# A change to a kernel

A Trainium2 kernel in raw Bass. Each change is traced through the code before it is run; then its result is given, and at the end why.

## The inputs

The reference program's inputs, by name, type and shape:

~~~text
x: float32 [8, 64, 256, 256]
L0_conv_gn_w: float32 [64]
L0_conv_gn_b: float32 [64]
L0_conv_gate_w: float32 [64, 64]
L0_conv_gate_b: float32 [64]
L0_conv_upd_w: float32 [64, 64]
L0_conv_upd_b: float32 [64]
L1_conv_norm1_w: float32 [64]
L1_conv_norm1_b: float32 [64]
L1_conv_fgn1_w: float32 [64, 2, 3, 3]
L1_conv_fgn1_b: float32 [64]
L1_conv_fgn2_w: float32 [1152, 64, 1, 1]
L1_conv_fgn2_b: float32 [1152]
L1_conv_norm2_w: float32 [64]
L1_conv_norm2_b: float32 [64]
L1_conv_ffn1_w: float32 [128, 64, 1, 1]
L1_conv_ffn1_b: float32 [128]
L1_conv_ffn2_w: float32 [64, 128, 1, 1]
L1_conv_ffn2_b: float32 [64]
~~~

## The kernel

This version passes the check below. Parts that the changes do not touch are left out, as marked.

~~~python
import numpy as np
import concourse.bass as bass
from concourse import mybir
from contextlib import ExitStack
FP32 = mybir.dt.float32
BF16 = mybir.dt.bfloat16
I32 = mybir.dt.int32
ALU = mybir.AluOpType
ACT = mybir.ActivationFunctionType
AX = mybir.AxisListType
C = 64
S = 256
HW = S * S
P = 128
KW = S // 2 + 1
GROUPS = 8
TAPS = 9
PW = KW + 2
TILE = 170
TILES = 20
CHUNK = TILE * TILES
CHUNKS = -(-S * PW // CHUNK)
FLAT_OUT = CHUNK * CHUNKS
HALO = 2 * PW + 2
# ... lines 25 to 27 left out
BLK = 512
BLKS = SPAN // BLK
NCH = S // ROWS
LNJ = SPAN // P
PI = float(np.pi)
PI_BELOW = 3.1415925
class Memory:
    def __init__(self, nc, stack):
        self.nc, self.stack = nc, stack
    def sb(self, name, shape, dt=FP32):
        return self.stack.enter_context(self.nc.sbuf_tensor(name, shape, dt))
    def ps(self, name, shape):
        return self.stack.enter_context(self.nc.psum_tensor(name, shape, FP32))
# ... lines 41 to 44 left out
def group_norm_statistics(nc, x_pairs, n_pairs, cst, d_scale, d_shift):
    span = 4096
    chunks = n_pairs * HW // span
    per = span // BLK
    with ExitStack() as stack:
# ... lines 50 to 60 left out
        shift = m.sb("st_shift", [P, n_pairs])
        eps = m.sb("st_eps", [P, 1])
        ps_mean = m.ps("st_ps_mean", [P, n_pairs])
        ps_var = m.ps("st_ps_var", [P, n_pairs])
        loaded = m.sems("st_loaded")
        counted = m.sems("st_counted")
        consts = m.sem("st_consts")
# ... lines 68 to 72 left out
        with nc.Block() as block:
            @block.sync
            def _(sp):
                sp.dma_start(group_avg[:, :], cst["group_avg"]).then_inc(consts, 16)
                for half in range(2):
                    rows = slice(half * C, half * C + C)
                    sp.dma_start(wb[rows, 0:1], cst["gn_w"]).then_inc(consts, 16)
                    sp.dma_start(wb[rows, 1:2], cst["gn_b"]).then_inc(consts, 16)
                with sp.Fori(0, n_pairs) as a:
                    with sp.Fori(0, HW // span // 2) as i:
                        for s in range(2):
                            sp.wait_ge(counted[s], a * (HW // span // 2) + (i + 1))
                            sp.dma_start(x_in[s][:, :], view[a, i * 2 + s, :, :]).then_inc(loaded[s], 16)
                sp.wait_ge(result_ready, 2)
                sp.dma_start(d_scale, scale[:, :]).then_inc(stored, 16)
                sp.dma_start(d_shift, shift[:, :]).then_inc(stored, 16)
                sp.wait_ge(stored, 32)
            @block.vector
            def _(dve):
                n = [0]
                def link(ins):
                    n[0] += 1
                    ins.then_inc(step, 1)
# ... lines 96 to 99 left out
                with dve.Fori(0, chunks // 2) as i:
                    for s in range(2):
                        dve.wait_ge(loaded[s], i * 16 + 16)
                        for k in range(per):
                            ins = dve.bn_stats(stats[:, bass.ds(i * (2 * per) + (s * per + k), 1), :],
                                               x_in[s][:, k * BLK:(k + 1) * BLK])
                        ins.then_inc(counted[s], 1)
# ... lines 107 to 109 left out
                for a in range(n_pairs):
                    ins = dve.bn_aggr(mv[:, a, :], stats[:, a * each:(a + 1) * each, :])
                link(ins)
# ... lines 113 to 117 left out
                link(dve.tensor_tensor(std[:, :], std[:, :], std[:, :], ALU.mult))
# ... lines 119 to 121 left out
                link(dve.tensor_scalar(scale[:, :], scale[:, :], wb[:, 0:1], None, ALU.mult))
                link(dve.tensor_tensor(shift[:, :], mean_g[:, :], scale[:, :], ALU.mult))
                dve.tensor_scalar(shift[:, :], shift[:, :], -1.0, wb[:, 1:2], ALU.mult, ALU.add).then_inc(result_ready, 2)
# ... lines 125 to 132 left out
            def _(act):
                act.wait_ge(std_ready, 1)
                act.wait_ge(var_ready, 1)
                act.activation(std[:, :], ps_var[:, :], ACT.Sqrt, bias=eps[:, 0:1]).then_inc(std_ready, 1)
def load_layer_norm_constants(eng, cst, center, var_pack, spread, sem):
    eng.dma_start(center[:, :], cst["center"]).then_inc(sem, 16)
    eng.dma_start(var_pack[:, :, :], cst["var_pack"]).then_inc(sem, 16)
    eng.dma_start(spread[:, :, :], cst["spread"]).then_inc(sem, 16)
def gated_scan_layer(nc, x_pairs, n_pairs, cst, d_scale, d_shift, d_y, d_xn):
    with ExitStack() as stack:
# ... lines 143 to 163 left out
        bias = m.sb("sc_bias", [P, 2])
        neg_bias = m.sb("sc_neg_bias", [P, 1])
        scale, shift = m.sb("sc_scale", [P, n_pairs]), m.sb("sc_shift", [P, n_pairs])
# ... lines 167 to 169 left out
        ps_gate = [m.ps(f"sc_ps_gate{i}", [P, BLK]) for i in range(2)]
        ps_upd = [m.ps(f"sc_ps_upd{i}", [P, BLK]) for i in range(2)]
        ps_center = [m.ps(f"sc_ps_center{i}", [P, BLK]) for i in range(2)]
        ps_var = m.ps("sc_ps_var", [P, BLK])
        ps_spread = m.ps("sc_ps_spread", [P, BLK])
        consts, zeroed, made = m.sem("sc_consts"), m.sem("sc_zeroed"), m.sem("sc_made")
# ... lines 176 to 185 left out
        def schedule(eng, start_pair, front, middle, back):
            with eng.Fori(0, n_pairs) as a:
                k0 = a * NCH
                start_pair(a)
                front(a, 0, 0, k0, a * half)
                front(a, 1, 1, k0 + 1, a * half)
                middle(a, 0, 0, k0, a * half)
                with eng.Fori(1, half) as i:
                    for s in range(2):
                        front(a, i * 2 + s, s, k0 + i * 2 + s, a * half + i)
                        back(a, i * 2 + (s - 2), s, k0 + i * 2 + (s - 2), a * half + i - 1)
                        middle(a, i * 2 + (s - 1), 1 - s, k0 + i * 2 + (s - 1),
                               a * half + i - (1 - s))
                back(a, NCH - 2, 0, k0 + NCH - 2, a * half + half - 1)
                middle(a, NCH - 1, 1, k0 + NCH - 1, a * half + half - 1)
                back(a, NCH - 1, 1, k0 + NCH - 1, a * half + half - 1)
        def nothing(*_):
            pass
        cols = lambda t, b: t[:, b * BLK:(b + 1) * BLK]
        row = lambda t, r: t[:, r * S:(r + 1) * S]
# ... lines 206 to 209 left out
        with nc.Block() as block:
            @block.sync
            def _(sp):
                load_layer_norm_constants(sp, cst, center, var_pack, spread, consts)
                sp.dma_start(scale[:, :], d_scale).then_inc(consts, 16)
                sp.dma_start(shift[:, :], d_shift).then_inc(consts, 16)
                sp.wait_ge(zeroed, 1)
                for h in range(2):
                    r = slice(h * C, h * C + C)
                    sp.dma_start(w_raw[r, 0, r], cst["gate_wT"]).then_inc(consts, 16)
                    sp.dma_start(w_raw[r, 1, r], cst["upd_wT"]).then_inc(consts, 16)
                    sp.dma_start(b_raw[r, :], cst["gate_upd_b"]).then_inc(consts, 16)
                    sp.dma_start(ln_wb[r, 0:1], cst["norm1_w"]).then_inc(consts, 16)
                    sp.dma_start(ln_wb[r, 1:2], cst["norm1_b"]).then_inc(consts, 16)
# ... lines 224 to 226 left out
                schedule(sp, nothing, front, nothing, nothing)
# ... lines 228 to 231 left out
            def _(pe):
# ... lines 233 to 236 left out
                def start_pair(a):
                    pe.wait_ge(folded, a + 1)
                    pe.wait_ge(gates_done, a * (NCH * BLKS) + 2)
                    for j in range(2):
                        ins = pe.matmul(ps_gate[0][:, j:j + 1], w_raw[:, j, :], shift_a[:, :], start=True, stop=True)
                    ins.then_inc(bias_mm, 1)
# ... lines 243 to 252 left out
                def middle(a, n, s, k, ks):
# ... lines 254 to 260 left out
                    for j in range(LNJ):
                        ins = pe.matmul(ps_var[0:2 * LNJ, 0:P], var_pack[:, j, :], square[:, j * P:(j + 1) * P],
                                        start=(j == 0), stop=(j == LNJ - 1))
                    ins.then_inc(var_mm, 1)
                def back(a, n, s, k, ks):
                    pe.wait_ge(rstd_done, k + 2)
                    per = BLK // P
                    for b in range(BLKS):
                        pe.wait_ge(normed, k * BLKS + (b + 1))
                        for j in range(per):
                            ins = pe.matmul(ps_spread[:, j * P:(j + 1) * P], spread[:, b * per + j, :], rstd[:, :],
                                            start=True, stop=True)
                        ins.then_inc(spread_mm, 1)
                schedule(pe, start_pair, front, middle, back)
            @block.scalar
            def _(act):
# ... lines 277 to 283 left out
                def front(a, n, s, k, ks):
                    act.wait_ge(row_done, k * ROWS + ROWS)
                    act.wait_ge(fed, k + 1)
                    for b in range(BLKS):
                        act.wait_ge(gate_mm, k * BLKS + (b + 2))
                        act.activation(cols(gate[s], b), ps_gate[b % 2][:, :], ACT.Sigmoid, bias=bias[:, 0:1])
                        act.activation(cols(keep[s], b), ps_gate[b % 2][:, :], ACT.Sigmoid, bias=neg_bias[:, 0:1],
                                       scale=-1.0).then_inc(gates_done, 1)
                def middle(a, n, s, k, ks):
                    for b in range(BLKS):
# ... lines 294 to 297 left out
                        act.activation(cols(centered[s], b), ps_center[b % 2][:, :], ACT.Identity,
# ... lines 299 to 301 left out
                    act.activation(std[:, :], ps_var[0:2 * LNJ, 0:P], ACT.Sqrt,
                                   bias=eps[0:2 * LNJ, 0:1]).then_inc(std_done, 1)
                    act.wait_ge(y_done, k + 3)
                    act.dma_start(y_v[a, n, :, :], y[s][:, :]).then_inc(y_stored[s], 16)
                def back(a, n, s, k, ks):
                    act.wait_ge(normed, k * BLKS + (BLKS + 1))
                    act.activation(xn[s][:, :], xn[s][:, :], ACT.Identity, bias=ln_wb[:, 1:2]).then_inc(xn_done, 1)
                    act.wait_ge(xn_done, k + 1)
                    act.dma_start(xn_v[a, n, :, :], xn[s][:, :]).then_inc(xn_stored[s], 16)
                schedule(act, start_pair, front, middle, back)
            @block.gpsimd
            def _(pool):
# ... lines 314 to 317 left out
                def front(a, n, s, k, ks):
                    pool.wait_ge(scanned, k + 2)
                    pool.wait_ge(row_done, k * ROWS + 2 * ROWS)
                    pool.tensor_tensor(feed[:, :], keep[s][:, :], across[:, :], ALU.mult).then_inc(fed, 1)
# ... lines 322 to 325 left out
                schedule(pool, nothing, front, nothing, nothing)
            @block.vector
            def _(dve):
# ... lines 329 to 337 left out
                def start_pair(a):
# ... lines 339 to 343 left out
                    dve.tensor_copy(scale_a[:, :], scale[:, bass.ds(a, 1)]).then_inc(fold_step, 1)
                    dve.wait_ge(fold_step, a * 3 + 2)
                    dve.tensor_copy(shift_a[:, :], shift[:, bass.ds(a, 1)])
                    dve.tensor_scalar(w_fold[:, :, :], w_raw[:, :, :], scale_a[:, 0:1], None,
                                      ALU.mult).then_inc(folded, 1)
                    dve.wait_ge(row_done, a * (NCH * ROWS) + 2 * ROWS)
                    dve.wait_ge(y_done, a * NCH + 2)
                    dve.memset(row(down[1], ROWS - 1), 0.0).then_inc(fold_step, 1)
                    dve.wait_ge(bias_mm, a + 1)
                    dve.tensor_tensor(bias[:, :], b_raw[:, :], ps_gate[0][:, 0:2], ALU.add).then_inc(fold_step, 1)
                    dve.wait_ge(fold_step, a * 3 + 4)
                    dve.tensor_scalar(neg_bias[:, :], bias[:, 0:1], -1.0, None, ALU.mult).then_inc(bias_ready, 1)
                def front(a, n, s, k, ks):
                    for b in range(BLKS):
# ... lines 358 to 361 left out
                        dve.scalar_tensor_tensor(cols(drive, b), ps_upd[b % 2][:, :], bias[:, 1:2], cols(keep[s], b),
                                                 ALU.add, ALU.mult).then_inc(driven, 1)
                    dve.wait_ge(driven, k * BLKS + (BLKS + 2))
                    dve.wait_ge(fed, k + 2)
                    for r in range(ROWS):
                        ins = dve.tensor_tensor_scan(row(across, r), row(gate[s], r), row(drive, r), 0.0,
                                                     ALU.mult, ALU.add)
                    ins.then_inc(scanned, 1)
                def height_scan(a, n, s, k, ks):
                    dve.wait_ge(fed, k + 3)
                    dve.wait_ge(y_done, k + 1)
                    for r in range(ROWS):
                        above = row(down[1 - s], ROWS - 1) if r == 0 else row(down[s], r - 1)
                        dve.wait_ge(row_done, k * ROWS + (2 * ROWS + r))
                        dve.tensor_tensor(row_part[:, :], row(gate[s], r), above, ALU.mult).then_inc(row_mult, 1)
                        dve.wait_ge(row_mult, k * ROWS + (r + 1))
                        dve.tensor_tensor(row(down[s], r), row_part[:, :], row(feed, r), ALU.add).then_inc(row_done, 1)
# ... lines 379 to 382 left out
                def back(a, n, s, k, ks):
                    dve.wait_ge(xn_stored[s], ks * 16 + 16)
                    for b in range(BLKS):
                        dve.wait_ge(spread_mm, k * BLKS + (b + 2))
                        dve.tensor_tensor(cols(xn[s], b), cols(centered[s], b), ps_spread[:, :],
                                          ALU.mult).then_inc(normed, 1)
                with dve.Fori(0, n_pairs) as a:
# ... lines 390 to 395 left out
                    with dve.Fori(1, half) as i:
# ... lines 397 to 404 left out
def constant_tables():
# ... lines 406 to 415 left out
    part = 2.0 * np.pi * np.outer(kw, n) / S
    twice = np.where(kw == 0, 1.0, 2.0)[:, None]
    from_re = twice * np.cos(part)
    from_im = -twice * np.sin(part)
# ... lines 420 to 429 left out
    tables = {
        "forward": tiles(forward), "inverse_h": tiles(inverse_h), "inverse_w": inverse_w,
        "center": center, "var_pack": var_pack, "spread": spread, "group_avg": group_avg,
        "group_of": (q[:, None] // 2 == q[None, :C]) * 1.0, "neg_identity": -np.eye(P),
# ... lines 434 to 439 left out
def forward_spectrum(nc, d_xn, n_images, cst, d_mp):
    n_batches = n_images * C // BATCH
    with ExitStack() as stack:
# ... lines 443 to 451 left out
        mag = [m.sb(f"fs_mag{s}", [P, BATCH, 2, PW]) for s in range(2)]
        phase = [m.sb(f"fs_phase{s}", [P, BATCH, 2, PW]) for s in range(2)]
        tail = FLAT_IN - (S + 1) * PW
        zeros = m.sb("fs_zeros", [P, tail])
        tiny = m.sb("fs_tiny", [P, 2])
        ps_col = [m.ps(f"fs_ps_col{i}", [P, 2, BLK]) for i in range(2)]
        ps_spec = [m.ps(f"fs_ps_spec{i}", [P, 2, BLK]) for i in range(2)]
        consts, zeroed, border = m.sem("fs_consts"), m.sem("fs_zeroed"), m.sem("fs_border")
# ... lines 460 to 469 left out
        rows_v = d_mp[:, :, PW:PW + S * PW].rearrange("g (n l) (t p w) -> g n t p l w", l=BATCH, p=P, w=PW)
# ... lines 471 to 477 left out
        def schedule(eng, batch):
            batch(0, 0, None)
            with eng.Fori(0, n_batches // 2 - 1) as i:
                batch(i * 2 + 1, 1, (i * 2, 0, i))
                batch(i * 2 + 2, 0, (i * 2 + 1, 1, i))
            i = n_batches // 2 - 1
            batch(i * 2 + 1, 1, (i * 2, 0, i))
        last = (n_batches - 1, 1, n_batches // 2 - 1)
        with nc.Block() as block:
            @block.sync
            def _(sp):
                sp.dma_start(forward[:, :, :, :], cst["forward"]).then_inc(consts, 16)
                sp.wait_ge(zeroed, 1)
                with sp.Fori(0, n_border) as j:
                    sp.dma_start(border_v[j, :, 0:PW], zeros[0:C, 0:PW]).then_inc(border, 16)
                    sp.dma_start(border_v[j, :, (S + 1) * PW:FLAT_IN], zeros[0:C, :]).then_inc(border, 16)
                with sp.Fori(0, n_batches) as b:
# ... lines 495 to 500 left out
            def _(pe):
# ... lines 502 to 504 left out
                def along_height(b, c):
# ... lines 506 to 510 left out
                    for wt in range(2):
                        for t in range(2):
                            ins = pe.matmul(ps_col[c % 2][:, wt, 0:2 * KW],
                                            x_in[c // LOAD][:, t, c % LOAD, wt * P:wt * P + P],
                                            forward[:, t, 0, :], start=(t == 0), stop=(t == 1))
                    ins.then_inc(col_mm, 1)
                def along_width(k, c):
# ... lines 518 to 521 left out
                    for kt in range(2):
                        for wt in range(2):
                            for ri in range(2):
                                left = z[:, wt, ri * KW:ri * KW + P] if kt == 0 else mirrored[c % 2][:, wt, ri, :]
                                ins = pe.matmul(ps_spec[c % 2][:, kt, 0:2 * KW], left,
                                                forward[:, wt, 0 if ri == 0 else 1 + kt, :],
                                                start=(wt == 0 and ri == 0), stop=(wt == 1 and ri == 1))
                    ins.then_inc(spec_mm, 1)
# ... lines 530 to 534 left out
                schedule(pe, batch)
                along_width(n_batches * BATCH - 1, BATCH - 1)
            @block.scalar
            def _(act):
# ... lines 539 to 547 left out
                def copy_spectrum(k, c, s, n):
# ... lines 549 to 551 left out
                    act.activation(spec[s][:, c, :, :], ps_spec[c % 2][:, :, 0:2 * KW], ACT.Identity,
                                   bias=tiny[:, 1:2]).then_inc(spec_copied, 1)
                def polar(step, n, s, ns):
# ... lines 555 to 560 left out
                    elif step == 1:
                        act.wait_ge(summed, n + 1)
                        act.activation(work_b[:, :, :], work_a[:, :, :], ACT.Sqrt).then_inc(rooted, 1)
                    elif step == 3:
# ... lines 565 to 570 left out
                        act.activation(inner(mag[s]), work_b[:, :, :], ACT.Identity, bias=tiny[:, 0:1]).then_inc(mag_done, 1)
                    elif step == 5:
# ... lines 573 to 575 left out
                    elif step == 7:
                        act.wait_ge(mag_done, n + 1)
                        act.wait_ge(phase_done, n + 2)
                        for g, plane in enumerate((mag[s], phase[s])):
                            for t in range(2):
                                act.dma_start(rows_v[g, n, t, :, :, :], plane[:, :, t, :]).then_inc(stored[s], 16)
# ... lines 582 to 588 left out
                schedule(act, batch)
                copy_spectrum(n_batches * BATCH - 1, BATCH - 1, 1, n_batches - 1)
                for c in range(BATCH):
                    polar(c, *last)
# ... lines 593 to 595 left out
            def _(pool):
# ... lines 597 to 602 left out
                def polar(n, s):
# ... lines 604 to 606 left out
                    pool.tensor_tensor(work_a[:, :, :], work_a[:, :, :], re_im(s)[1], ALU.mult).then_inc(ratio, 1)
                with pool.Fori(0, n_batches // 2) as i:
# ... lines 609 to 611 left out
            def _(dve):
# ... lines 613 to 615 left out
                def mirror(k, c):
                    dve.wait_ge(col_copied, k + 3)
                    dve.wait_ge(spec_mm, k + 1)
                    for ri in range(2):
                        first = ri * KW
                        ins = dve.tensor_copy(mirrored[c % 2][:, :, ri, :],
                                              by_col[c % 2][:, :, first + 1:first + KW][:, :, ::-1])
                    ins.then_inc(col_mirrored, 1)
                def polar(step, n, s, ns):
# ... lines 625 to 632 left out
                        dve.scalar_tensor_tensor(work_a[:, :, :], work_c[:, :, :], 1e-18, work_b[:, :, :],
                                                 ALU.max, ALU.add).then_inc(divisor, 1)
                    elif step == 3:
                        dve.wait_ge(divisor, n + 1)
                        dve.tensor_scalar(work_c[:, :, :], re, 0.0, PI, ALU.is_lt, ALU.mult).then_inc(half_turn, 1)
                        dve.wait_ge(half_turn, n * 2 + 1)
                        c_int = work_c[:, :, :].bitcast(I32)
                        dve.scalar_tensor_tensor(c_int, im.bitcast(I32), SIGN, c_int,
                                                 ALU.bitwise_and, ALU.bitwise_or).then_inc(half_turn, 1)
                    elif step == 6:
                        dve.wait_ge(angle, n + 1)
                        b_int = work_b[:, :, :].bitcast(I32)
                        dve.scalar_tensor_tensor(b_int, re.bitcast(I32), SIGN, b_int,
                                                 ALU.bitwise_and, ALU.bitwise_xor).then_inc(signed, 1)
                        dve.wait_ge(signed, n + 1)
                        dve.wait_ge(half_turn, n * 2 + 2)
                        dve.wait_ge(stored[s], ns * 64 + 16)
                        dve.scalar_tensor_tensor(inner(phase[s]), work_b[:, :, :], 2.0, work_c[:, :, :],
                                                 ALU.mult, ALU.add).then_inc(phase_done, 1)
                def batch(n, s, former):
                    for c in range(BATCH):
                        mirror(n * BATCH + c, c)
                        if former:
                            polar(c, *former)
                schedule(dve, batch)
                for c in range(BATCH):
                    polar(c, *last)
def dynamic_filter(nc, d_mp, n_images, cst, d_f):
# ... lines 661 to 667 stand in the diff
        hidden = m.sb("df_hidden", [C + 1, 2 * CHUNK])
        sums = m.sb("df_sums", [P, 2, 2 * CHUNK])
        turned = m.sb("df_turned", [P, CHUNK])
        terms = [m.sb(f"df_terms{t}", [P, 2, TAPS, TILE]) for t in range(2)]
        partial = [m.sb(f"df_partial{t}", [P, 2, 4, TILE]) for t in range(2)]
# ... lines 673 to 686 stand in the diff
        logit_mm, max_done, shifted = m.sem("df_logit_mm"), m.sem("df_max_done"), m.sem("df_shifted")
        exped, window_used, halved = m.sem("df_exped"), m.sem("df_window_used"), m.sem("df_halved")
        sum_step, sum_done = m.sem("df_sum_step"), m.sem("df_sum_done")
        log_taken, log_seen, inverted = m.sem("df_log_taken"), m.sem("df_log_seen"), m.sem("df_inverted")
        divided, filtered, quarter_step = m.sem("df_divided"), m.sem("df_filtered"), m.sem("df_quarter_step")
        trig_done, result_done, stored = m.sem("df_trig_done"), m.sem("df_result_done"), m.sem("df_stored")
# ... lines 693 to 711 stand in the diff
            chunk(N - 1, False, True)
            for seg in range(len(segments)):
                between(N - 1, seg)
        def nothing(*_):
            pass
# ... lines 717 to 723 stand in the diff
                sp.dma_start(filter_w[C:C + 1, :, :], cst["fgn2_bT"]).then_inc(consts, 16)
                sp.dma_start(neg_identity32[:, :], cst["neg_identity"]).then_inc(consts, 16)
                sp.sem_inc(stored, 16)
                def load(n):
                    sp.wait_ge(loaded, n * 32)
                    for g in range(2):
                        sp.dma_start(plane[g * C:g * C + C, bass.ds(n % 3 * WIN, WIN)],
                                     d_mp[g, bass.ds(n // CHUNKS * C, C), bass.ds(n % CHUNKS * CHUNK, WIN)]
                                     ).then_inc(loaded, 16)
                def store(n):
                    sp.wait_ge(result_done, n + 2)
                    sp.wait_ge(stored, n * 32 + 16)
                    for g in range(2):
                        sp.dma_start(d_f[g, bass.ds(n // CHUNKS * C, C), bass.ds(n % CHUNKS * CHUNK, CHUNK)],
                                     turned[g * C:g * C + C, :]).then_inc(stored, 16)
                for n in range(3):
                    load(n)
                sp.wait_ge(window_used, TILES + 2)
                load(3)
                with sp.Fori(1, N - 3) as n:
                    sp.wait_ge(window_used, n * TILES + (TILES + 2))
                    load(n + 3)
                    store(n - 1)
                with sp.Fori(N - 3, N + 1) as n:
                    store(n - 1)
# ... lines 749 to 768 stand in the diff
                                        filter_w[:, tap, :], hidden[:, bass.ds(n % 2 * CHUNK + at(it, t), TILE)],
                                        start=(tap % 3 == 0), stop=False, skip_group_check=True)
                    ins.then_inc(logit_mm, 1)
                    if not last:
                        convolve(n + 1, it, t)
                    pe.wait_ge(max_done, T + 1)
                    for b in range(3):
                        ins = pe.matmul(ps_logit[t][:, b, 0:T3], neg_identity[:, :],
# ... lines 777 to 783 stand in the diff
            @block.scalar
# ... lines 785 to 808 stand in the diff
                        w = sums[:, 0, bass.ds(base, CHUNK)]
                        act.wait_ge(sum_done, n * TILES + (TILES + 2))
                        act.activation(w, w, ACT.Ln).then_inc(log_taken, 1)
                        act.wait_ge(log_taken, n + 1)
                        act.sem_inc(log_seen, 1)
                        act.activation(w, w, ACT.Exp, scale=-1.0).then_inc(inverted, 1)
                    elif seg == 2:
                        theta = sums[C:P, 1, bass.ds(base, CHUNK)]
                        act.wait_ge(filtered, n + 1)
                        act.wait_ge(stored, n * 32 + 16)
                        act.activation(turned[0:C, :], theta, ACT.Abs).then_inc(quarter_step, 1)
                        act.activation(turned[C:P, :], theta, ACT.Sin).then_inc(quarter_step, 1)
                        act.wait_ge(quarter_step, n * 3 + 1)
                        act.activation(turned[0:C, :], turned[0:C, :], ACT.Sin, bias=quarter[0:C, 0:1],
# ... lines 823 to 841 stand in the diff
                    pool.wait_ge(sum_done, T + 1)
                    pool.tensor_tensor(acc[:, 0, :, :], w[:, 0, 0:4, :], w[:, 0, 4:8, :], ALU.add).then_inc(sum_step, 1)
                    pool.wait_ge(sum_step, T * 3 + 1)
                    pool.wait_ge(halved, T + 1)
                    pool.tensor_tensor(acc[:, :, 0:2, :], acc[:, :, 0:2, :], acc[:, :, 2:4, :], ALU.add).then_inc(sum_step, 1)
                    pool.wait_ge(sum_step, T * 3 + 2)
                    pool.tensor_tensor(acc[:, :, 0, :], acc[:, :, 0, :], acc[:, :, 1, :], ALU.add).then_inc(sum_step, 1)
                    pool.wait_ge(result_done, n)
                    pool.wait_ge(sum_step, T * 3 + 3)
                    pool.tensor_tensor(sums[:, :, bass.ds(n % 2 * CHUNK + at(it, t), TILE)], acc[:, :, 0, :],
                                       w[:, :, 8, :], ALU.add).then_inc(sum_done, 1)
                schedule(pool, tile_step, nothing, nothing)
            @block.vector
            def _(dve):
                dve.sem_inc(window_used, 2)
# ... lines 857 to 872 stand in the diff
                    first = plane[:, bass.ds(n % 3 * WIN + at(it, t), TILE)]
                    window = bass.AP(tensor=first.tensor, offset=first.offset,
                                     ap=[list(first.ap[0]), [PW, 3], [1, 3], [1, TILE]])
                    w = terms[t]
                    dve.wait_ge(sum_done, T + 1)
                    dve.wait_ge(exped, T + 3)
                    dve.tensor_tensor(w[:, 1, :, :].rearrange("p (a b) q -> p a b q", a=3),
                                      w[:, 0, :, :].rearrange("p (a b) q -> p a b q", a=3), window,
                                      ALU.mult).then_inc(window_used, 1)
                    dve.wait_ge(window_used, T + 3)
                    dve.tensor_tensor(partial[t][:, 1, :, :], w[:, 1, 0:4, :], w[:, 1, 4:8, :], ALU.add).then_inc(halved, 1)
                def between(n, seg):
                    base = n % 2 * CHUNK
                    whole = sums[:, 1, bass.ds(base, CHUNK)]
                    if seg == 1:
                        dve.wait_ge(inverted, n + 1)
                        dve.tensor_tensor(whole, whole, sums[:, 0, bass.ds(base, CHUNK)], ALU.mult).then_inc(divided, 1)
                        theta = sums[C:P, 1, bass.ds(base, CHUNK)]
                        dve.wait_ge(divided, n + 2)
                        dve.tensor_scalar(theta, theta, PI_BELOW, -PI_BELOW, ALU.min, ALU.max).then_inc(filtered, 1)
                    elif seg == 3:
                        dve.wait_ge(trig_done, n + 1)
                        dve.tensor_tensor(turned[:, :], turned[:, :], whole, ALU.mult).then_inc(result_done, 1)
                find_max(0, 0)
                schedule(dve, tile_step, between, nothing)
def inverse_spectrum(nc, d_f, n_images, cst, d_x):
    n_batches = n_images * C // LOAD
    with ExitStack() as stack:
# ... lines 901 to 908 left out
        ps_re = m.ps("is_ps_re", [P, LOAD, S])
        ps_im = m.ps("is_ps_im", [P, LOAD, S])
        ps_x = m.ps("is_ps_x", [P, LOAD, 2, S])
        consts, loaded, stored = m.sem("is_consts"), m.sems("is_loaded"), m.sems("is_stored")
        re_mm, re_copied, fixed_step, fixed = m.sem("is_re_mm"), m.sem("is_re_copied"), m.sem("is_fixed_step"), m.sem("is_fixed")
        im_mm, im_copied, x_mm, x_copied = m.sem("is_im_mm"), m.sem("is_im_copied"), m.sem("is_x_mm"), m.sem("is_x_copied")
        f_v = d_f[:, :, 0:S * PW].rearrange("g (n l) (t p w) -> g n t p l w", l=LOAD, p=P, w=PW)
        x_v = d_x.rearrange("(n l) (t p) w -> n t p l w", l=LOAD, p=P)
        def schedule(eng, real, imaginary, image_of):
            real(0, 0, 0)
            with eng.Fori(0, n_batches // 2 - 1) as i:
                for s in range(2):
                    imaginary(i * 2 + s, s, i)
                    real(i * 2 + (s + 1), 1 - s, i + s)
                    image_of(i * 2 + s, s, i)
            i = n_batches // 2 - 1
            imaginary(i * 2, 0, i)
            real(i * 2 + 1, 1, i)
            image_of(i * 2, 0, i)
            imaginary(i * 2 + 1, 1, i)
            image_of(i * 2 + 1, 1, i)
        def nothing(*_):
            pass
        with nc.Block() as block:
            @block.sync
            def _(sp):
                sp.dma_start(inverse_h[:, :, :, :], cst["inverse_h"]).then_inc(consts, 16)
                sp.dma_start(inverse_w[:, :, :], cst["inverse_w"]).then_inc(consts, 16)
                def load(n, s, ns):
                    sp.wait_ge(im_mm, n * 2)
                    for g, part in enumerate((f_re, f_im)):
                        for t in range(2):
                            sp.dma_start(part[s][:, t, :, :], f_v[g, n, t, :, :, 0:KW]).then_inc(loaded[s], 16)
# ... lines 942 to 945 left out
                schedule(sp, load, nothing, store)
# ... lines 947 to 949 left out
            def _(pe):
                pe.sem_inc(im_mm, 4)
                pe.wait_ge(consts, 32)
                def along_height(n, s, out, tables, copied, signal):
                    for c in range(LOAD):
                        if c % 2 == 0:
                            pe.wait_ge(copied, n * 2 + (c // 2 + 1))
                        for t in range(2):
                            for ri, part in enumerate((f_re, f_im)):
                                ins = pe.matmul(out[:, c, :], part[s][:, t, c, 0:P], inverse_h[:, t, tables[ri], :],
                                                start=(t == 0 and ri == 0), stop=(t == 1 and ri == 1))
                        if c % 2:
                            ins.then_inc(signal, 1)
                def real_part(n, s, ns):
                    pe.wait_ge(loaded[s], ns * 64 + 64)
# ... lines 965 to 968 left out
                def along_width(n, s, ns):
                    for c in range(LOAD):
# ... lines 971 to 973 left out
                        for t in range(2):
                            for ri, part in enumerate((col_re, col_im)):
                                ins = pe.matmul(ps_x[:, c, t, :], part[s][:, c, t * P:t * P + P], inverse_w[:, ri, :],
                                                start=(ri == 0), stop=(ri == 1))
                        ins.then_inc(x_mm, 1)
                schedule(pe, real_part, imaginary_part, along_width)
            @block.scalar
            def _(act):
# ... lines 982 to 993 left out
                schedule(act, copy_re, copy_im, nothing)
            @block.vector
            def _(dve):
# ... lines 997 to 999 left out
                def fix(n, s, ns):
                    dve.wait_ge(re_mm, n * 2 + 2)
                    dve.tensor_copy(f_im[s][:, :, :, 0], f_re[s][:, :, :, KW - 1])
                    dve.tensor_scalar(f_re[s][:, :, :, 0], f_im[s][:, :, :, KW - 1], -1.0, None, ALU.mult).then_inc(fixed, 1)
# ... lines 1004 to 1008 left out
                schedule(dve, fix, nothing, copy_x)
def feed_forward(nc, d_y, d_x, n_pairs, cst, out_pairs):
    N = n_pairs * NCH
    with ExitStack() as stack:
# ... lines 1013 to 1019 left out
        normed = [m.sb(f"ff_normed{i}", [P, BLK]) for i in range(2)]
        hidden = [m.sb(f"ff_hidden{i}", [P, 2, BLK]) for i in range(2)]
# ... lines 1022 to 1030 left out
        ps_center = [m.ps(f"ff_ps_center{i}", [P, BLK]) for i in range(2)]
        ps_var = m.ps("ff_ps_var", [P, BLK])
        ps_spread = m.ps("ff_ps_spread", [P, BLK])
        ps_hidden = [m.ps(f"ff_ps_hidden{i}", [P, BLK]) for i in range(2)]
        ps_out = [m.ps(f"ff_ps_out{i}", [P, BLK]) for i in range(2)]
        consts, prepared, bias_mm = m.sem("ff_consts"), m.sem("ff_prepared"), m.sem("ff_bias_mm")
        loaded, stored = m.sems("ff_loaded"), m.sems("ff_stored")
# ... lines 1038 to 1042 left out
        cols = lambda t, b: t[:, b * BLK:(b + 1) * BLK]
# ... lines 1044 to 1047 left out
        def schedule(eng, opening, back, closing):
            opening(0, 0, 0)
            closing(0, 0, 0)
            with eng.Fori(0, N // 2 - 1) as i:
                for s in (1, 0):
                    k = i * 2 + (2 - s)
                    ks = i + (1 - s)
                    opening(k, s, ks)
                    back(i * 2 + (1 - s), 1 - s, i)
                    closing(k, s, ks)
            opening(N - 1, 1, N // 2 - 1)
            back(N - 2, 0, N // 2 - 1)
            closing(N - 1, 1, N // 2 - 1)
            back(N - 1, 1, N // 2 - 1)
        def nothing(*_):
            pass
        with nc.Block() as block:
            @block.sync
            def _(sp):
                load_layer_norm_constants(sp, cst, center, var_pack, spread, consts)
                sp.dma_start(w2[:, :], cst["ffn2_wT"]).then_inc(consts, 16)
                sp.dma_start(b1_raw[:, :], cst["ffn1_b"]).then_inc(consts, 16)
                for h in range(2):
                    r = slice(h * C, h * C + C)
                    sp.dma_start(w1_raw[r, :], cst["ffn1_wT"]).then_inc(consts, 16)
                    sp.dma_start(b2[r, :], cst["ffn2_b"]).then_inc(consts, 16)
                    sp.dma_start(ln_wb[r, 0:1], cst["norm2_w"]).then_inc(consts, 16)
                sp.dma_start(ln_wb[0:C, 1:2], cst["norm2_b"]).then_inc(consts, 16)
                def load(k, s, ks):
                    sp.wait_ge(added, k + 1)
                    sp.dma_start(y[s][:, :], y_v[k // NCH, k % NCH, :, :]).then_inc(loaded[s], 16)
                    sp.dma_start(x[s][:, :], x_v[k // NCH, k % NCH, :, :]).then_inc(loaded[s], 16)
                schedule(sp, load, nothing, nothing)
# ... lines 1081 to 1083 left out
            def _(pool):
                pool.sem_inc(added, 2)
                def add(k, s, ks):
                    pool.wait_ge(loaded[s], ks * 32 + 32)
                    pool.wait_ge(out_done, k * BLKS)
                    pool.tensor_tensor(x1[s][:, :], y[s][:, :], x[s][:, :], ALU.add).then_inc(added, 1)
                schedule(pool, add, nothing, nothing)
            @block.tensor
            def _(pe):
# ... lines 1093 to 1103 left out
                def variance(k, s, ks):
                    pe.wait_ge(squared, k * BLKS + (BLKS + 2))
                    pe.wait_ge(std_done, k)
                    for j in range(LNJ):
                        ins = pe.matmul(ps_var[0:2 * LNJ, 0:P], var_pack[:, j, :], square[:, j * P:(j + 1) * P],
                                        start=(j == 0), stop=(j == LNJ - 1))
                    ins.then_inc(var_mm, 1)
                def network(k, s, ks):
                    per = BLK // P
                    pe.wait_ge(rstd_done, k + 1)
                    for step in range(BLKS + 2):
                        b = step
                        if b < BLKS:
                            pe.wait_ge(norm_done, k * BLKS + (b + 1))
                            for j in range(per):
                                ins = pe.matmul(ps_spread[:, j * P:(j + 1) * P], spread[:, b * per + j, :], rstd[:, :],
                                                start=True, stop=True)
                            ins.then_inc(spread_mm, 1)
# ... lines 1122 to 1130 left out
                        if b >= 0:
                            pe.wait_ge(out_done, k * BLKS + (b + 3))
                            for i in range(2):
                                r = slice(i * C, i * C + C)
                                pe.wait_ge(gelu_done, k * (2 * BLKS) + (2 * b + i + 3))
                                pe.matmul(ps_out[b % 2][r, :], w2[:, :], hidden[b % 2][:, i, :], start=True,
                                          stop=True).then_inc(second_mm, 1)
                schedule(pe, centre, network, variance)
            @block.scalar
            def _(act):
# ... lines 1141 to 1150 left out
                def deviation(k, s, ks):
                    act.wait_ge(var_mm, k + 1)
                    act.wait_ge(rstd_done, k)
                    act.activation(std[:, :], ps_var[0:2 * LNJ, 0:P], ACT.Sqrt,
                                   bias=eps[0:2 * LNJ, 0:1]).then_inc(std_done, 1)
                def gelus(k, s, ks):
                    for b in range(BLKS):
                        for i in range(2):
                            act.wait_ge(first_mm, k * (2 * BLKS) + (2 * b + i + 4))
                            act.wait_ge(second_mm, k * (2 * BLKS) + (2 * b + i + 1))
                            act.activation(hidden[b % 2][:, i, :], ps_hidden[i][:, :], ACT.Gelu,
                                           bias=b1[:, 0:1]).then_inc(gelu_done, 1)
                    act.wait_ge(out_done, k * BLKS + 2 * BLKS)
                    act.dma_start(out_v[k // NCH, k % NCH, :, :], result[s][:, :]).then_inc(stored[s], 16)
                schedule(act, squares, gelus, deviation)
            @block.vector
            def _(dve):
# ... lines 1168 to 1173 left out
                dve.tensor_scalar(w1[:, :], w1_raw[:, :], ln_wb[:, 0:1], None, ALU.mult).then_inc(prepared, 1)
# ... lines 1175 to 1180 left out
                def norms(k, s, ks):
                    dve.wait_ge(stored[s], ks * 16 + 16)
                    for step in range(BLKS + 2):
                        b = step
                        if b < BLKS:
                            dve.wait_ge(first_mm, k * (2 * BLKS) + (2 * b + 1))
                            dve.wait_ge(spread_mm, k * BLKS + (b + 1))
                            dve.tensor_tensor(normed[b % 2][:, :], cols(centered[s], b), ps_spread[:, :],
                                              ALU.mult).then_inc(norm_done, 1)
# ... lines 1190 to 1194 left out
                schedule(dve, nothing, norms, reciprocals)
# ... lines 1196 to 1214 left out
def lay_out(inputs):
    g = {k: np.asarray(v) for k, v in inputs.items()}
    column = lambda v: v.reshape(-1, 1)
    return {
# ... lines 1219 to 1223 left out
        "fgn1_w": g["L1_conv_fgn1_w"].reshape(2 * C, TAPS),
        "fgn1_b": column(g["L1_conv_fgn1_b"]),
        "fgn2_wT": g["L1_conv_fgn2_w"].reshape(2 * C, TAPS, C).transpose(2, 1, 0),
        "fgn2_bT": g["L1_conv_fgn2_b"].reshape(1, 2 * C, TAPS).transpose(0, 2, 1),
# ... lines 1228 to 1242 left out
~~~

## The check

Each version is built for the chip and then run in the instruction-level simulator with its race detector on. The run must end, and the outputs must be finite and agree with the reference within bounds. A version can fail by a data race, a semaphore race, a deadlock, NaN or inf, wrong values, a read of memory that it has not written, or a refusal by the build. The simulator fills memory that was never written with NaN and refuses most reads of bytes that still belong to an earlier tile.

## Change 1, to the kernel above

~~~diff
--- before.py
+++ after.py
@@ -661,7 +661,9 @@
     WIN = CHUNK + HALO
     N = n_images * CHUNKS
     T3 = 3 * TILE
-    segments = [(0, 3), (3, 6), (6, 8), (8, TILES // 2)]
+    STEPS = TILES // 2
+    segments = [(0, 3), (3, 6), (6, 8), (8, STEPS)]
+    parts = [0, 8, STEPS]
     with ExitStack() as stack:
         m = Memory(nc, stack)
         plane = m.sb("df_plane", [P, 3 * WIN])
@@ -673,14 +675,14 @@
         largest = [m.sb(f"df_largest{t}", [P, TILE], BF16) for t in range(2)]
         group_of = m.sb("df_group_of", [P, C])
         conv_taps = m.sb("df_conv_taps", [P, TAPS])
-        conv_w = m.sb("df_conv_w", [P, TAPS, C])
-        conv_b = m.sb("df_conv_b", [C, 1])
+        conv_w = m.sb("df_conv_w", [P, 3, 4, 2, C])
+        conv_b = m.sb("df_conv_b", [P, 1])
         filter_w = m.sb("df_filter_w", [C + 1, TAPS, P])
         neg_identity32 = m.sb("df_neg_identity32", [P, P])
         neg_identity = m.sb("df_neg_identity", [P, P], BF16)
         quarter = m.sb("df_quarter", [P, 1])
         ps_logit = [m.ps(f"df_ps_logit{t}", [P, 3, BLK]) for t in range(2)]
-        ps_conv = [m.ps(f"df_ps_conv{t}", [P, BLK]) for t in range(2)]
+        ps_conv = m.ps("df_ps_conv", [P, BLK])
         consts, prepared, ones_set = m.sem("df_consts"), m.sem("df_prepared"), m.sem("df_ones_set")
         loaded = m.sem("df_loaded")
         conv_mm, conv_copied, activated = m.sem("df_conv_mm"), m.sem("df_conv_copied"), m.sem("df_activated")
@@ -693,19 +695,19 @@
         tile_of = lambda n, it, t: n * TILES + it * 2 + t
         at = lambda it, t: it * (2 * TILE) + t * TILE
         logits = lambda t: ps_logit[t][:, :, 0:T3]
-        def schedule(eng, tile_step, between, end_chunk):
+        def schedule(eng, tile_step, between, after):
             def chunk(n, first, last):
                 for seg, (lo, hi) in enumerate(segments):
                     final = last and seg == len(segments) - 1
                     with eng.Fori(lo, hi - final) as it:
                         for t in range(2):
-                            tile_step(n, it, t, last, False)
+                            tile_step(n, it, t, seg, last, False)
                     if final:
                         for t in range(2):
-                            tile_step(n, hi - 1, t, last, t == 1)
+                            tile_step(n, hi - 1, t, seg, last, t == 1)
+                    after(n, seg, last)
                     if not first:
                         between(n - 1, seg)
-                end_chunk(n, last)
             chunk(0, True, False)
             with eng.Fori(1, N - 1) as n:
                 chunk(n, False, False)
@@ -717,7 +719,8 @@
         with nc.Block() as block:
             @block.sync
             def _(sp):
-                sp.dma_start(conv_b[:, :], cst["fgn1_b"]).then_inc(consts, 16)
+                for h in range(2):
+                    sp.dma_start(conv_b[h * C:h * C + C, :], cst["fgn1_b"]).then_inc(consts, 16)
                 sp.dma_start(conv_taps[:, :], cst["fgn1_w"]).then_inc(consts, 16)
                 sp.dma_start(group_of[:, :], cst["group_of"]).then_inc(consts, 16)
                 sp.dma_start(filter_w[0:C, :, :], cst["fgn2_wT"]).then_inc(consts, 16)
@@ -749,20 +752,22 @@
                 sp.wait_ge(stored, N * 32 + 16)
             @block.tensor
             def _(pe):
-                pe.wait_ge(consts, 6 * 16)
+                pe.wait_ge(consts, 7 * 16)
                 pe.wait_ge(prepared, 2)
                 pe.wait_ge(ones_set, 1)
                 def convolve(n, it, t):
-                    pe.wait_ge(loaded, n * 32 + 32)
-                    pe.wait_ge(conv_copied, tile_of(n, it, t) + 1)
-                    for tap in range(TAPS):
-                        window = n % 3 * WIN + at(it, t) + (tap // 3 * PW + tap % 3)
-                        ins = pe.matmul(ps_conv[t][0:C, 0:TILE], conv_w[:, tap, :], plane[:, bass.ds(window, TILE)],
-                                        start=(tap == 0), stop=(tap == TAPS - 1))
-                    ins.then_inc(conv_mm, 1)
-                def tile_step(n, it, t, last, very_last):
+                    if t == 0:
+                        pe.wait_ge(loaded, n * 32 + 32)
+                        pe.wait_ge(conv_copied, n * STEPS * 2 + (it * 2 + 1))
+                    for shift in range(t * 6, t * 6 + 6):
+                        window = n % 3 * WIN + at(it, 0) + (shift // 4 * PW + shift % 4)
+                        ins = pe.matmul(ps_conv[:, 0:TILE], conv_w[:, shift // 4, shift % 4, :, :],
+                                        plane[:, bass.ds(window, TILE, 2)], start=(shift == 0), stop=(shift == 11))
+                    if t == 1:
+                        ins.then_inc(conv_mm, 1)
+                def tile_step(n, it, t, seg, last, very_last):
                     T = tile_of(n, it, t)
-                    pe.wait_ge(activated, n + 1)
+                    pe.wait_ge(activated, n * 2 + (1 + (seg == len(segments) - 1)))
                     pe.wait_ge(exped, T + 1)
                     for tap in range(TAPS):
                         ins = pe.matmul(ps_logit[t][:, tap // 3, tap % 3 * TILE:tap % 3 * TILE + TILE],
@@ -777,7 +782,7 @@
                                         largest[t][:, :].unsqueeze(1).to_broadcast([P, 3, TILE]),
                                         start=False, stop=True, skip_group_check=True)
                     ins.then_inc(shifted, 1)
-                with pe.Fori(0, TILES // 2) as it:
+                with pe.Fori(0, STEPS) as it:
                     for t in range(2):
                         convolve(0, it, t)
                 schedule(pe, tile_step, nothing, nothing)
@@ -785,24 +790,27 @@
             def _(act):
                 act.sem_inc(conv_copied, 2)
                 act.sem_inc(exped, 2)
-                act.wait_ge(consts, 6 * 16)
+                act.wait_ge(consts, 7 * 16)
                 act.wait_ge(prepared, 2)
-                def copy_conv(n, it, t):
-                    act.wait_ge(conv_mm, tile_of(n, it, t) + 1)
-                    act.activation(hidden[0:C, bass.ds(n % 2 * CHUNK + at(it, t), TILE)], ps_conv[t][0:C, 0:TILE],
-                                   ACT.Identity, bias=conv_b[:, 0:1]).then_inc(conv_copied, 1)
-                def activate(n):
-                    act.wait_ge(conv_copied, n * TILES + (TILES + 2))
-                    h = hidden[0:C, bass.ds(n % 2 * CHUNK, CHUNK)]
+                def copy_conv(n, it):
+                    act.wait_ge(conv_mm, n * STEPS + (it + 1))
+                    for odd in range(2):
+                        act.activation(hidden[0:C, bass.ds(n % 2 * CHUNK + (it * (2 * TILE) + odd), TILE, 2)],
+                                       ps_conv[odd * C:odd * C + C, 0:TILE],
+                                       ACT.Identity, bias=conv_b[odd * C:odd * C + C, 0:1]).then_inc(conv_copied, 1)
+                def activate(n, part):
+                    lo, hi = parts[part], parts[part + 1]
+                    act.wait_ge(conv_copied, n * STEPS * 2 + (hi * 2 + 2))
+                    h = hidden[0:C, bass.ds(n % 2 * CHUNK + lo * 2 * TILE, (hi - lo) * 2 * TILE)]
                     act.activation(h, h, ACT.Gelu).then_inc(activated, 1)
-                def tile_step(n, it, t, last, very_last):
+                def tile_step(n, it, t, seg, last, very_last):
                     T = tile_of(n, it, t)
                     act.wait_ge(sum_done, T + 1)
                     act.wait_ge(shifted, T + 1)
                     act.activation(terms[t][:, 0, :, :].rearrange("p (b c) q -> p b (c q)", b=3), logits(t),
                                    ACT.Exp).then_inc(exped, 1)
-                    if not last:
-                        copy_conv(n + 1, it, t)
+                    if not last and t:
+                        copy_conv(n + 1, it)
                 def between(n, seg):
                     base = n % 2 * CHUNK
                     if seg == 0:
@@ -823,19 +831,20 @@
                                        scale=-1.0).then_inc(quarter_step, 1)
                         act.wait_ge(quarter_step, n * 3 + 2)
                         act.activation(theta, sums[0:C, 1, bass.ds(base, CHUNK)], ACT.Copy).then_inc(trig_done, 1)
-                def end_chunk(n, last):
-                    if not last:
-                        activate(n + 1)
-                with act.Fori(0, TILES // 2) as it:
-                    for t in range(2):
-                        copy_conv(0, it, t)
-                activate(0)
-                schedule(act, tile_step, between, end_chunk)
+                def after(n, seg, last):
+                    if seg == 0:
+                        activate(n, 1)
+                    elif seg == len(segments) - 2 and not last:
+                        activate(n + 1, 0)
+                with act.Fori(0, STEPS) as it:
+                    copy_conv(0, it)
+                activate(0, 0)
+                schedule(act, tile_step, between, after)
             @block.gpsimd
             def _(pool):
                 pool.memset(hidden[C:C + 1, :], 1.0).then_inc(ones_set, 1)
                 pool.sem_inc(sum_done, 2)
-                def tile_step(n, it, t, last, very_last):
+                def tile_step(n, it, t, seg, last, very_last):
                     T = tile_of(n, it, t)
                     w, acc = terms[t], partial[t]
                     pool.wait_ge(exped, T + 3)
@@ -857,16 +866,21 @@
                 dve.sem_inc(divided, 1)
                 dve.sem_inc(result_done, 1)
                 dve.memset(quarter[:, :], PI / 2).then_inc(prepared, 1)
-                dve.wait_ge(consts, 6 * 16)
+                dve.wait_ge(consts, 7 * 16)
                 dve.tensor_copy(neg_identity[:, :], neg_identity32[:, :])
-                for tap in range(TAPS):
-                    ins = dve.tensor_scalar(conv_w[:, tap, :], group_of[:, :], conv_taps[:, tap:tap + 1], None, ALU.mult)
+                for row in range(3):
+                    dve.memset(conv_w[:, row, 3, 0, :], 0.0)
+                    dve.memset(conv_w[:, row, 0, 1, :], 0.0)
+                    for tap in range(3):
+                        for odd in range(2):
+                            ins = dve.tensor_scalar(conv_w[:, row, tap + odd, odd, :], group_of[:, :],
+                                                    conv_taps[:, row * 3 + tap:row * 3 + tap + 1], None, ALU.mult)
                 ins.then_inc(prepared, 1)
                 def find_max(T, t):
                     dve.wait_ge(logit_mm, T + 1)
                     dve.tensor_reduce(largest[t][:, :], logits(t).rearrange("p b (c q) -> p q b c", q=TILE),
                                       AX.XY, ALU.max).then_inc(max_done, 1)
-                def tile_step(n, it, t, last, very_last):
+                def tile_step(n, it, t, seg, last, very_last):
                     T = tile_of(n, it, t)
                     if not very_last:
                         find_max(T + 1, 1 - t)
~~~

### Trace

1. Hunks in order.
 - Sizes: `STEPS = TILES // 2` = 10, `parts = [0, 8, 10]`.
 - Buffers: `conv_w` becomes [P, 3, 4, 2, C], `conv_b` becomes [P, 1], `ps_conv` goes from two one-bank tensors to one.
 - `schedule`: `tile_step` gains `seg`, and `after(n, seg, last)` replaces `end_chunk`.
 - SP: `conv_b` is loaded twice.
 - PE: `consts` wait is 7*16; `convolve` does 12 shifts per pair of tiles, six per `t`, with step-2 windows; `conv_mm` rises once per pair; the count in the `activated` wait is new.
 - ACT: `copy_conv` makes two stride-2 copies per pair; `activate` works by part; `after` calls it.
 - Pool: signature only.
 - DVE: `conv_w` is filled with zeros and shifted taps; signature.

2. Space. KW = 129, PW = 131, HALO = 264, WIN = 3664. The printed SBUF tensors are: plane 43968, hidden 27200, sums 54400, turned 13600, terms 24480, partial 10880, filter_w 4608, conv_w 6144, the rest under 2 KiB. That is about 187000 bytes, below the roughly 208 KiB that the Trainium skill gives as usable. PSUM is 6 banks of logits plus 1, so 7 of 8.

3. Do the weights give the right convolution? Output half `odd`, column q, stands for position 2q+odd. Shift s reads x[2q+s], so its tap is s-odd, which is `conv_w[:, row, tap + odd, odd, :]`. The holes are s=3 for odd 0 and s=0 for odd 1, and both are memset. All eight slots per row are written before the last `ins.then_inc(prepared, 1)` on DVE. The slots written are disjoint. The stationary operand has 2*64 = 128 columns and the output is `ps_conv[:, 0:TILE]`, 128 partitions by 170 columns, within one bank. The arithmetic closes.

4. Are the windows in bounds? At it=9 the last shift starts at 3060 + 262 + 3 and reads to +338, index 3663 = WIN-1. For the hidden copy, odd=1, it=9: 3061 + 338 = 3399, the last column of a half. The elements are all inside. Whether `bass.ds` tests start + size*step instead is not printed; the excess would be one element.

5. Constants. The loads are conv_b twice, conv_taps, group_of, filter_w twice, neg_identity32: seven, matching `7 * 16`. The odd copy reads PSUM partitions 64 to 127 with bias `conv_b[64:128]` and writes hidden 0 to 63; the same engine already moves `theta` from C:P to `turned[0:C, :]`, so the shape has a working precedent, and the start partitions are 32-aligned.

6. Accumulation group split. Six shifts run at t=0 and six at t=1, with logit matmuls between. `start=(shift == 0)` clears bits only in the conv bank, and logits lie in other banks, so the partial sum survives.

7. `activated`. The prologue `activate(0, 0)` gives 1. In chunk n, after seg 0 comes `activate(n, 1)` (2n+2), and after seg 2 `activate(n + 1, 0)` (2n+3). PE waits 2n+1 in segs 0 to 2 and 2n+2 in seg 3. Seg 3 starts at it=8, where part 1 starts. `activate(n, 1)` waits `conv_copied` at 20n+22, which is all of chunk n, copied during chunk n-1. `activate(n + 1, 0)` waits 20(n+1)+18, and after seg 2 of chunk n exactly 8 pairs are copied: 2 + 20(n+1) + 16. It is met. No cycle here: PE in seg 1 needs 2n+1 only. The last chunk skips the `n + 1` part, and its own part 1 still runs.

8. Reuse of the single `ps_conv`. Pair p = n*10 + it. ACT begins with `act.sem_inc(conv_copied, 2)` and each copy adds one, so after pair p-1 is wholly copied the value is 2 + 2p. PE waits at t=0 with `pe.wait_ge(conv_copied, n * STEPS * 2 + (it * 2 + 1))`, which is 2p+1.
 - p=0: wait 1, value 2. Nothing to protect.
 - p=1: wait 3. Value 3 is reached when the even copy of pair 0 has finished. The odd copy, which reads `ps_conv[64:128, 0:170]`, gives the 4th count.
 - p=15: wait 31; 2 + 30 = 32 would be the full count, so again the odd copy of pair 14 is not covered.
 - p=99: wait 199 against 200.
 So PE may issue `start=(shift == 0)` into all 128 partitions while the odd copy is still reading partitions 64 to 127.

9. Is the wait perhaps one short on purpose, with another edge closing it? The old form waited T+1 with two buffers: tile T needs T-1 copies, 2 + T-1 = T+1, exact. With one buffer and two copies per pair the same initial 2 needs 2p+2. In the prologue `with pe.Fori(0, STEPS) as it:` runs only `convolve(0, it, t)`, whose other wait is `loaded`, raised by SP. ACT's `copy_conv(0, it)` waits `conv_mm`, which orders PE before ACT, not the reverse. No edge from the odd copy to the next pair's first matmul exists.

10. Could the steady state hide it? There `convolve` at t=0 follows the logit matmuls, which wait `exped >= T+1`, i.e. exp of tile T-2. For T even, T-2 is the t=0 tile of the previous pair, before `copy_conv` of that pair on ACT. So that edge does not cover the odd copy either. The first exposure is in any case the prologue, at pair 1.

11. Is the overlap also real in time? After the even copy's increment the odd copy has 170 columns to read on ACT, and PE is waiting only on that increment. The Trainium skill says that a TensorE write and a ScalarE read of one bank and quadrant at once raise a PSUM collision, and that nothing arbitrates. Quadrants 64-95 and 96-127 are shared. The first matmul also overwrites odd results before they are read.

12. Remaining: hidden's half (n+1)%2 is rewritten by copies after `conv_mm` from PE, which follows chunk n-1's logit matmuls in PE program order, and TensorE matmuls complete in program order. Plane reload waits on `window_used`, behind `exped` and `shifted` of the same chunk, whose convolution came a chunk earlier. These close. `conv_copied` is raised by ACT alone, so no ambiguity among incrementers.

13. Weighing: counts, weights and waits on `activated` hold; the `bass.ds` end test is an unseen doubt. The `conv_copied` wait is one below what the single bank requires, on every pair from the second onward. The forecast is a data race between PE's first matmul of pair 1 and ACT's odd copy of pair 0 on `ps_conv`.

Verdict before the run: it fails with a data race (chance of passing: 5 in 100).

### Result

The version failed with a data race.

~~~text
PsumBankConflict: PSUM bank conflict (core 0): PE WRITE(df_ps_conv) and the earlier Activation READ(df_ps_conv) both use PSUM bank 6, partitions 64-95, and nothing orders them: the earlier instruction is Activation instruction #4291 and engine PE is only synchronized with Activation instructions through #4290.
Prior Instruction I-5085 : ACT Activation out=[dt.float32@df_hidden_set:R[Activation_tmp_5083][[6800, 64], [2, 170]]] in=[dt.float32@df_ps_conv_set+32768:[[512, 64], [1, 170]], dt.float32@df_conv_b_set+64:[[1, 64], [1, 1]], 1, 0] func=ActivationFunctionType.Identity  update:S[df_conv_copied]++1
Current Instruction I-3461 :  PE Matmult out=[dt.float32@df_ps_conv_set:[[512, 128], [1, 170]]] in=[dt.float32@df_plane_set:R[PE_tmp_3459][[10992, 128], [2, 170]], dt.float32@df_conv_w_set:[[1536, 128], [1, 128]]] start_tensor_calc=True stop_tensor_calc=False tile_size=(128, 128) tile_position=(0, 0) 
~~~

## Trying a fix

Step 8 found this fault. The unordered Activation instruction #4291 is the odd copy: `df_ps_conv_set+32768` is 64 * 512, so partition 64. PE is synchronized only through #4290, the even copy. The wait must reach 2p+2, covering both copies of pair p-1.

~~~diff
--- before.py
+++ after.py
@@ -759,5 +759,5 @@
                     if t == 0:
                         pe.wait_ge(loaded, n * 32 + 32)
-                        pe.wait_ge(conv_copied, n * STEPS * 2 + (it * 2 + 1))
+                        pe.wait_ge(conv_copied, n * STEPS * 2 + (it * 2 + 2))
                     for shift in range(t * 6, t * 6 + 6):
                         window = n % 3 * WIN + at(it, 0) + (shift // 4 * PW + shift % 4)
~~~

The first pair still meets its wait with the initial 2; each later pair waits for both earlier copies. No cycle follows: the odd copy of pair p-1 needs only `conv_mm` of that pair and exps of earlier tiles, all ahead of pair p in PE order. The `activated` counts stay as they were. The remaining risk is a later fault hidden by this early stop, such as one in the interleaved `hidden` writes or the split activation, which looks small. Chance of passing: 88 in 100.

The patched version passed the check.

The run confirms that the wait of 2p+2 closes the race on the single bank, and that no second fault which the check can find was hidden behind it; the patched version was not run on a chip. The patch cures the fault. It gives up only the overlap of the odd copy with the next pair's first matmul, which one bank does not allow. The forecast's "needs only" is false: `act.wait_ge(sum_done, T + 1)` also stands ahead of the steady-state copy. It asks for a sum made by Pool, which is not in PE order; the run ended, so that wait closes no cycle.

## Why change 1 failed

The code's counts decide the case: where no other edge orders the last reader of a shared buffer before the next write, the guarding wait must reach that reader's count, and here two counted copies drain the one bank. Before the change, two `ps_conv` tensors let tile T start after T-1 copies, so T+1 was exact.

On a chip, the Trainium skill says, a TensorE write and a ScalarE read of one bank and quadrant at once raise a collision and mostly spoil the read.

The trace in hindsight. Step 8 decided it, by setting the wait of 2p+1 against the full count of 2p+2. Step 9 holds on why the old T+1 was exact, and step 10 on `exped` giving no covering edge. The doubt left open in step 4, whether `bass.ds` tests start + size*step, is settled for this builder: the patched version has the same windows and copies. The message does not name the loop trip, so a first exposure at pair 1 is likely, not shown. Step 11's claim of real overlap on a chip rests on the skill page and is not run.

To carry over. When the number of buffers or the number of counted reads per round changes, recompute the producer's wait, with any initial increment of the semaphore, so that it requires the last read of the round that used the same buffer, unless another edge already orders that read before the write.
